# A change to a kernel

A Trainium2 kernel in raw Bass. Each change is traced through the code before it is run; then its result is given, and at the end why.

## The inputs

From the reference program:

~~~python
kernel_name = 'mk_adaln_ffn_d1_seqx_r8_8c658a'
~~~

The reference program's inputs, by name, type and shape:

~~~text
x: float32 [8, 128, 512]
condB_coeff: float32 [8]
mask_Bx4096x4096_ik1: int32 [8, 512, 512]
L0_cond_W: float32 [512, 512]
L0_cond_b: float32 [512]
L0_ffn_gate_w: float32 [16, 512]
L0_ffn_bias: float32 [16]
L0_ffn_Wg: float32 [16, 256, 512]
L0_ffn_Wu: float32 [16, 256, 512]
L0_ffn_Wd: float32 [16, 512, 256]
L0_ffn_Sg: float32 [256, 512]
L0_ffn_Su: float32 [256, 512]
L0_ffn_Sd: float32 [512, 256]
~~~

## The kernel

This version passes the check below. Parts that the changes do not touch are left out, as marked.

~~~python
from contextlib import ExitStack
import concourse.bass as bass
from concourse import mybir
F32 = mybir.dt.float32
F32R = mybir.dt.float32r
BF16 = mybir.dt.bfloat16
I32 = mybir.dt.int32
U32 = mybir.dt.uint32
ALU = mybir.AluOpType
ACT = mybir.ActivationFunctionType
AX_X = mybir.AxisListType.X
P = 128
LOG_P = 7
TOPK = 4
WORD_BITS = 24
AHEAD = 3
PAIR = 2
MARK = 64
def const_layout(E, n_slots):
    return {
        "ident": P, "before": P, "ones": P, "column": P, "slot": n_slots, "power": n_slots,
        "expert": E, "upto": E * E, "below": E * E, "run": E + 2, "token1": 1, "trash": 1,
    }
def adaln_ffn(nc, xT, x, coeff, mask, WT, bias_cond, gateT, bias_gate, WguT, WdT, SguT, SdT, consts, out):
    n_tiles = xT.shape[0]
    H = x.shape[2]
    KH = H // P
    E = gateT.shape[2]
    KI = WdT.shape[2]
    I = KI * P
    NT = n_tiles * P
    ROW = H + E
    MIN_SLOTS = TOPK * n_tiles
    MAX_SLOTS = MIN_SLOTS + E - 1
    NS = 2 * WORD_BITS
    assert MAX_SLOTS <= NS
    SH = n_tiles
    with ExitStack() as ctx:
        def sb(name, shape, dt=F32):
            return ctx.enter_context(nc.sbuf_tensor(name, shape, dt))
        def bank(name):
            return ctx.enter_context(nc.psum_tensor(name, [P, 512], F32))
        def sem(name):
            return ctx.enter_context(nc.semaphore(name))
        h_rows = nc.dram_tensor("h_rows", [NT, ROW], F32, kind="Internal").ap()
        raw_gu = [sb(f"raw_gu{i}", [P, KH, 2 * I]) for i in range(2)]
        raw_d = [sb(f"raw_d{i}", [P, KI, H]) for i in range(2)]
        gu_hi = sb("gu_hi", [P, 2, KH, 2 * I], F32R)
        gu_lo = sb("gu_lo", [P, 2, KH, 2 * I], F32R)
# ... lines 50 to 69 left out
        const, at = {}, 0
# ... lines 71 to 76 left out
        slot_b = sb("slot_b", [P, NS, E], BF16)
# ... lines 78 to 84 left out
        idxf = sb("idxf", [P, PAIR, 8])
        hot = sb("hot", [P, PAIR, E, TOPK])
        wsum = sb("wsum", [P, n_tiles])
        winv = sb("winv", [P, n_tiles])
        cw = sb("cw", [P, n_tiles, E])
        sel = sb("sel", [P, n_tiles, E], F32R)
        sel_all = sb("sel_all", [P, E], F32R)
        pos_i = sb("pos_i", [P, n_tiles * E], I32)
        sl_i = sb("sl_i", [P, n_tiles * E], I32)
        col_b = sb("col_b", [P, E, n_tiles], BF16)
        sl_f = sb("sl_f", [P, n_tiles, E])
        sl_b = sb("sl_b", [P, n_tiles, E], BF16)
        nt_i = sb("nt_i", [P, E], I32)
        nt_f = sb("nt_f", [P, E])
        end_f = sb("end_f", [P, E])
        base_f = sb("base_f", [P, E])
        active = sb("active", [P, E])
        active_e = sb("active_e", [P, E])
        rank = sb("rank", [P, E])
        last_run = sb("last_run", [P, 1])
        run_f = sb("run_f", [P, NS])
        run_i = sb("run_i", [1, NS], I32)
        run_odd = sb("run_odd", [1, NS], I32)
        first = sb("first", [P, NS])
        first_i = sb("first_i", [1, NS], I32)
        runs_f = sb("runs_f", [P, E + 2])
        runs_i = sb("runs_i", [1, E + 2], I32)
        words_f = sb("words_f", [P, 8])
        words = sb("words", [1, 8], I32)
        AV = sb("AV", [P, n_tiles, 2, NS, E], BF16)
        found = sb("found", [P, NS])
        pad = sb("pad", [P, NS])
        take_i = sb("take_i", [P, NS], U32)
        give_i = sb("give_i", [P, NS], U32)
        cw_row = sb("cw_row", [P, E])
        cw_col = sb("cw_col", [P, MAX_SLOTS])
        scratch = raw_mask[:].rearrange("p a b -> p (a b)")
        def part(start, *shape):
            n = 1
            for d in shape:
                n *= d
            v = scratch[:, start:start + n].bitcast(F32)
            return v.rearrange("p (a b) -> p a b", a=shape[0])
        ended = part(0, NS, E)
        ended_a = part(NS * E, NS, E)
        begun = part(2 * NS * E, NS, E)
        tri = part(3 * NS * E, E, E)
        at_run = part(3 * NS * E, E + 2, E)
        at = 3 * NS * E + (E + 2) * E
        B = [scratch[:, at + i * NT // 2:at + (i + 1) * NT // 2].bitcast(BF16).rearrange("p (c t) -> p c t", t=n_tiles)
             for i in range(2)]
        at += NT
        hot_e = scratch[:, at:at + NS * E // 2].bitcast(BF16).rearrange("p (s e) -> p s e", e=E)
        flags = part(at + NS * E // 2, 2, NS)
        ps_a = [bank(f"ps_a{i}") for i in range(2)]
        ps_b = [bank(f"ps_b{i}") for i in range(2)]
        ps_t = [bank(f"ps_t{i}") for i in range(2)]
        ps_z = bank("ps_z")
        ps_g = bank("ps_g")
        ps_gate = [ps_g, ps_z]
        PIECES = [slice(0, KH // 2), slice(KH // 2, KH)]
        (s_small, s_whi, s_wlo, s_xhi, s_xlo, s_sign, s_cond, s_h, s_hT, s_hThi, s_hTlo,
         s_gate, s_gwhi, s_gwlo, s_sig, s_cw, s_cwst, s_sel, s_pos, s_words, s_dve, s_B, s_list, s_idx,
         s_up, s_silu, s_zmul, s_zT, s_zhi, s_zlo, s_down, s_ysh, s_yex, s_trash,
         s_guhi, s_gulo, s_dhi, s_dlo, s_xgT, s_xghi, s_xglo, s_cwsel, s_scat, s_done, s_bias, s_eq, s_av, s_avp,
         s_ranked, s_hot) = [
            sem(n) for n in (
                "small whi wlo xhi xlo sign cond h hT hThi hTlo gate gwhi gwlo sig cw cwst sel pos "
                "words dve B list idx up silu zmul zT zhi zlo down ysh yex trash guhi gulo dhi dlo xgT xghi xglo "
                "cwsel scat done bias eq av avp ranked hot").split()]
        s_w = [sem(f"w{i}") for i in range(len(PIECES))]
        s_sw = [sem(f"sw{i}") for i in range(len(PIECES) + 1)]
        s_xT = [sem(f"xT{i}") for i in range(2)]
        s_hst = [sem(f"hst{i}") for i in range(2)]
        s_mask = [sem(f"mask{i}") for i in range(2)]
        s_xnat = [sem(f"xnat{i}") for i in range(2)]
        s_yst = [sem(f"yst{i}") for i in range(2)]
        s_rawgu = [sem(f"rawgu{i}") for i in range(2)]
        s_rawd = [sem(f"rawd{i}") for i in range(2)]
        s_gath = [sem(f"gath{i}") for i in range(AHEAD)]
        N_SMALL = 3
        N_SPLIT = 5
        SPLIT_SHARED = [3, 5, 7]
        SPLIT_AT = SH - 2
        ACT_AV, POOL_AV = range(0, n_tiles // 2), range(n_tiles // 2, n_tiles)
        lists_after = {3: range(0, 3), 4: range(3, 7), 5: range(7, 12), 6: range(12, E)}
        def slots(eng, inner, last):
            eng.wait_ge(s_words, 1)
            count = eng.value_load(words[0:1, 0:1], min_val=MIN_SLOTS, max_val=MAX_SLOTS)
            def step(s):
                if s + 1 < MIN_SLOTS:
                    inner(s)
                    step(s + 1)
                elif s + 1 == MAX_SLOTS:
                    last(s)
                else:
                    with eng.If(count > s + 1):
                        inner(s)
                        step(s + 1)
                    with eng.Else():
                        last(s)
            step(0)
        def flag_words(eng, kind):
            return [eng.value_load(words[0:1, 1 + 2 * kind + i:2 + 2 * kind + i], min_val=0, max_val=(1 << WORD_BITS) - 1)
                    for i in range(2)]
        def flag(pair, s):
            return (pair[s // WORD_BITS] >> (s % WORD_BITS)) & 1
        class Next:
            def __init__(self, eng):
                self.eng = eng
                eng.wait_ge(s_words, 1)
                self.word = flag_words(eng, 0)
                self.at = {}
            def look(self, s):
                run = self.eng.value_load(run_i[0:1, s:s + 1], min_val=0, max_val=E - 1)
                self.at[s] = (self.eng.snap(flag(self.word, s)), self.eng.snap(run & 1), run)
            def loads(self, s):
                return (((self.at[s][2] + 1) >> 1) + 1) * 16
            def branch(self, s, split, keep):
                is_next, odd, _ = self.at[s]
                with self.eng.If(is_next > 0):
                    with self.eng.If(odd > 0):
                        split(0)
                    with self.eng.Else():
                        split(1)
                with self.eng.Else():
                    keep()
            def split(self, s, done, counted, n, split):
                def keep():
                    self.eng.wait_ge(done, counted)
                    self.eng.sem_inc(done, n)
                self.branch(s, split, keep)
        block = ctx.enter_context(nc.Block())
        @block.sync
        def _(sp):
            def tile_in(t):
                if t >= 2:
                    sp.wait_ge(s_xhi, t - 1)
                    sp.wait_ge(s_xlo, t - 1)
                    sp.wait_ge(s_sign, t - 1)
                sp.dma_start(raw_xT[t % 2][:], xT[t]).then_inc(s_xT[t % 2], 16)
                sp.dma_start(raw_mask[:, t % 2, :], mask[t].rearrange("p k n -> p (k n)")).then_inc(s_mask[t % 2], 16)
            sp.dma_start(raw_xT[0][:], xT[0]).then_inc(s_xT[0], 16)
            for p, done in zip(PIECES, s_w):
                sp.dma_start(raw_gu[0][:, p], WT[:, p]).then_inc(done, 16)
            sp.dma_start(raw_mask[:, 0, :], mask[0].rearrange("p k n -> p (k n)")).then_inc(s_mask[0], 16)
            sp.dma_start(b_cond[:], bias_cond).then_inc(s_bias, 16)
            sp.dma_start(c_col[:], coeff).then_inc(s_bias, 16)
            tile_in(1)
            for dst, src in ((raw_gate[:], gateT), (b_gate[:], bias_gate), (k_all[:], consts)):
                sp.dma_start(dst, src).then_inc(s_small, 16)
            for t in range(n_tiles):
                if t + 2 < n_tiles:
                    tile_in(t + 2)
                if t in (1, 2):
                    p = PIECES[t - 1]
                    sp.dma_start(raw_gu[1][:, p], SguT[:, p]).then_inc(s_sw[t - 1], 16)
                if t == 3:
                    sp.dma_start(raw_d[1][:], SdT).then_inc(s_sw[2], 16)
# ... lines 244 to 246 left out
            sp.dma_start(h_rows.rearrange("(t p) c -> p t c", p=P)[:, :, H:ROW], cw[:]).then_inc(s_cwst, 16)
            def load(e1, i, raw, weights, done):
                sp.dma_start(raw[i][:], weights[bass.ds(e1 - 1, 1), :, :, :].rearrange("e p k n -> (e p) k n"))\
                    .then_inc(done[i], 16)
            def run_in(e1, i):
                load(e1, i, raw_gu, WguT, s_rawgu)
                load(e1, i, raw_d, WdT, s_rawd)
            def residual_in(m):
                sp.dma_start(x_nat[m % 2], x[m]).then_inc(s_xnat[m % 2], 16)
            def rows_out(m):
                sp.wait_ge(s_ysh, m + 1)
                sp.dma_start(out[m * P:(m + 1) * P, :], y[m % 2][:]).then_inc(s_yst[m % 2], 16)
                if m + 2 < SH:
                    residual_in(m + 2)
# ... lines 261 to 265 left out
            for m in range(3):
                rows_out(m)
            sp.wait_ge(s_words, 1)
            sp.wait_ge(s_whi, N_SPLIT)
            sp.wait_ge(s_wlo, N_SPLIT)
            for r in range(2):
                run_in(sp.value_load(runs_i[0:1, r:r + 1], min_val=1, max_val=E), r)
            for m in range(3, SH - 1):
                rows_out(m)
            def next_but_one(s, i, e1):
                sp.wait_ge(s_guhi, 2 * (s + 1))
                sp.wait_ge(s_gulo, 2 * (s + 1))
                load(e1, i, raw_gu, WguT, s_rawgu)
                sp.wait_ge(s_dhi, s + 1)
                sp.wait_ge(s_dlo, s + 1)
                load(e1, i, raw_d, WdT, s_rawd)
            def slot(s):
                with sp.If(sp.value_load(first_i[0:1, s:s + 1], min_val=0, max_val=1) > 0):
                    run = sp.value_load(run_i[0:1, s:s + 1], min_val=0, max_val=E - 1)
                    e1 = sp.value_load(runs_i[0:1, bass.ds(run + 2, 1)], min_val=0, max_val=E)
                    with sp.If(e1 > 0):
                        known = sp.value_load(runs_i[0:1, bass.ds(run + 2, 1)], min_val=1, max_val=E)
                        with sp.If((run & 1) > 0):
                            next_but_one(s, 1, known)
                        with sp.Else():
                            next_but_one(s, 0, known)
            def inner(s):
                slot(s)
                if s == 0:
                    rows_out(SH - 1)
            slots(sp, inner, lambda s: None)
            sp.wait_ge(s_done, 1)
        def gather(pool, s):
            if s >= AHEAD:
                pool.wait_ge(s_xgT, s - AHEAD + 1)
                pool.wait_ge(s_cwsel, s - AHEAD + 1)
            pool.indirect_dma_start(xg[s % AHEAD][:], None, h_rows, bass.IndirectOffsetOnAxis(ap=take_i[:, s:s + 1], axis=0))\
                .then_inc(s_gath[s % AHEAD], 16)
        @block.gpsimd
        def _(pool):
            for t in range(n_tiles):
                pool.wait_ge(s_mask[t % 2], 16 * (t // 2 + 1))
                if t >= 2:
                    pool.wait_ge(s_cond, t - 1)
                pool.tensor_scalar(sign[t % 2][:], raw_mask[:, t % 2, :], 2, -1, ALU.mult, ALU.add).then_inc(s_sign, 1)
            def experts_of_slots():
                pool.wait_ge(s_ranked, 2)
                pool.tensor_tensor(hot_e, begun, ended, ALU.subtract).then_inc(s_hot, 1)
            pool.wait_ge(s_small, 16 * N_SMALL)
            for t in POOL_AV:
                pool.wait_ge(s_eq, t + 1)
                pool.tensor_scalar(AV[:, t, 0], AV[:, t, 1], const["token1"], None, ALU.mult).then_inc(s_avp, 1)
            experts_of_slots()
            pool.wait_ge(s_idx, 2)
            for q in s_hst:
                pool.wait_ge(q, 16 * (n_tiles // 2))
            pool.wait_ge(s_cwst, 16)
            for s in range(AHEAD):
                gather(pool, s)
            pool.wait_ge(s_dhi, 1)
            pool.tensor_tensor(d_lo[:, 0], raw_d[0][:], d_hi[:, 0], ALU.subtract).then_inc(s_dlo, 1)
            def scatter(s):
                pool.wait_ge(s_yex, s + 1)
                if s == 0:
                    pool.wait_ge(s_trash, 16)
                    for i in range(2):
                        pool.wait_ge(s_yst[i], 16 * (SH // 2))
                if s:
                    pool.wait_ge(s_scat, 16 * s)
                pool.indirect_dma_start(out, bass.IndirectOffsetOnAxis(ap=give_i[:, s:s + 1], axis=0), y[s % 2][:], None,
                                        compute_op=ALU.add).then_inc(s_scat, 16)
            after = Next(pool)
            def d_low(s):
                after.split(s - 1, s_dlo, s, 1, lambda i: halves(pool, i, s))
            def halves(eng, i, s):
                eng.wait_ge(s_dhi, s + 1)
                eng.tensor_tensor(d_lo[:, i], raw_d[i][:], d_hi[:, i], ALU.subtract).then_inc(s_dlo, 1)
            def inner(s):
                if AHEAD <= s + 2 < MAX_SLOTS:
                    gather(pool, s + 2)
                if s:
                    d_low(s)
                after.look(s)
                if s >= 2:
                    scatter(s - 2)
            def last(s):
                d_low(s)
                scatter(s - 2)
                scatter(s - 1)
                scatter(s)
                if s + 1 < MAX_SLOTS:
                    pool.wait_ge(s_gath[(s + 1) % AHEAD], 16 * ((s + 1) // AHEAD + 1))
                pool.wait_ge(s_scat, 16 * (s + 1))
                pool.sem_inc(s_done, 1)
            slots(pool, inner, last)
        @block.scalar
        def _(act):
            def high_of(dst, src):
                act.copy(dst, src).then_inc(s_whi, 1)
            def x_hi(t):
                if t >= n_tiles:
                    return
                act.wait_ge(s_xT[t % 2], 16 * (t // 2 + 1))
                if t >= 2:
                    act.wait_ge(s_cond, t - 1)
                act.copy(xT_hi[t % 2][:], raw_xT[t % 2][:]).then_inc(s_xhi, 1)
            x_hi(0)
            for p, done in zip(PIECES, s_w):
                act.wait_ge(done, 16)
                high_of(gu_hi[:, 0, p], raw_gu[0][:, p])
            x_hi(1)
            act.wait_ge(s_small, 16 * N_SMALL)
            act.copy(gate_hi[:], raw_gate[:]).then_inc(s_gwhi, 1)
            for t in range(n_tiles + 1):
# ... lines 380 to 383 left out
                if t in SPLIT_SHARED[:2]:
                    n = SPLIT_SHARED.index(t)
                    act.wait_ge(s_sw[n], 16)
                    high_of(gu_hi[:, 1, PIECES[n]], raw_gu[1][:, PIECES[n]])
                if t == SPLIT_SHARED[2]:
                    act.wait_ge(s_sw[2], 16)
                    high_of(d_hi[:, 1], raw_d[1][:])
                if t >= PAIR + 1 and t % PAIR or t == n_tiles:
                    j = (t - PAIR) // PAIR
                    act.wait_ge(s_gate, PAIR * (j + 1))
                    at = slice(PAIR * j, PAIR * (j + 1))
                    act.activation(scores[:, at], ps_gate[j % 2][:, at.start * E:at.stop * E], ACT.Sigmoid).then_inc(s_sig, 1)
            def silu_of(m):
                act.wait_ge(s_up, m + 1)
                if m >= 2:
                    act.wait_ge(s_zT, m - 1)
                act.activation(silu[m % 2][:], ps_a[m % 2][:, 0:I], ACT.Silu).then_inc(s_silu, 1)
            def zT_hi_of(m):
                act.wait_ge(s_zT, m + 1)
                if m >= 2:
                    act.wait_ge(s_down, m - 1)
                act.copy(zT_hi[m % 2][:], ps_z[:, 0:I]).then_inc(s_zhi, 1)
            for m in range(SH):
                silu_of(m)
                if m:
                    zT_hi_of(m - 1)
                if m == 1:
                    for t in ACT_AV:
                        act.wait_ge(s_eq, t + 1)
                        act.activation(AV[:, t, 0], AV[:, t, 1], ACT.Copy, scale=const["token1"]).then_inc(s_av, 1)
                if m == SPLIT_AT:
                    act.wait_ge(s_rawgu[0], 16)
                    for p in PIECES:
                        act.copy(gu_hi[:, 0, p], raw_gu[0][:, p]).then_inc(s_guhi, 1)
                    act.wait_ge(s_rawd[0], 16)
                    act.copy(d_hi[:, 0], raw_d[0][:]).then_inc(s_dhi, 1)
            def row_hi(s):
                act.wait_ge(s_xgT, s + 1)
                act.wait_ge(s_up, SH + s - 1)
                act.copy(xT_hi[s % 2][:], ps_t[s % 2][:]).then_inc(s_xghi, 1)
            def weighted(s):
                act.wait_ge(s_down, SH + s + 1)
                act.wait_ge(s_cwsel, s + 1)
                if s < 2:
                    act.wait_ge(s_yst[s % 2], 16 * (SH // 2))
                else:
                    act.wait_ge(s_scat, 16 * (s - 1))
                act.activation(y[s % 2][:], ps_b[s % 2][:], ACT.Copy, scale=cw_col[:, s:s + 1]).then_inc(s_yex, 1)
            row_hi(0)
            after = Next(act)
            def d_high(s):
                def split(i):
                    act.wait_ge(s_rawd[i], after.loads(s - 1))
                    act.wait_ge(s_down, SH + s - 1)
                    act.copy(d_hi[:, i], raw_d[i][:]).then_inc(s_dhi, 1)
                after.split(s - 1, s_dhi, s, 1, split)
            def high(s):
                def others():
                    zT_hi_of(SH + s - 1)
                    if s >= 2:
                        weighted(s - 2)
                def split(i):
                    act.wait_ge(s_rawgu[i], after.loads(s))
                    act.wait_ge(s_up, SH + s)
                    act.copy(gu_hi[:, i, PIECES[0]], raw_gu[i][:, PIECES[0]]).then_inc(s_guhi, 1)
                    others()
                    act.copy(gu_hi[:, i, PIECES[1]], raw_gu[i][:, PIECES[1]]).then_inc(s_guhi, 1)
                    row_hi(s + 1)
                def keep():
                    act.wait_ge(s_guhi, 2 * (s + 1))
                    act.sem_inc(s_guhi, 2)
                    others()
                    row_hi(s + 1)
                after.branch(s, split, keep)
            def inner(s):
                if s:
                    d_high(s)
                high(s)
                after.look(s + 1)
                silu_of(SH + s)
            def last(s):
                d_high(s)
                zT_hi_of(SH + s - 1)
                weighted(s - 2)
                silu_of(SH + s)
                weighted(s - 1)
                zT_hi_of(SH + s)
                weighted(s)
# ... lines 472 to 474 left out
        def _(dve):
            step = [0]
            def link(ins):
                step[0] += 1
                ins.then_inc(s_dve, 1)
            def linked():
                dve.wait_ge(s_dve, step[0])
            def chain(ins):
                link(ins)
                linked()
            def x_lo(t):
                if t >= n_tiles:
                    return
                dve.wait_ge(s_xhi, t + 1)
                if t >= 2:
                    dve.wait_ge(s_cond, t - 1)
                dve.tensor_tensor(xT_lo[t % 2][:], raw_xT[t % 2][:], xT_hi[t % 2][:], ALU.subtract).then_inc(s_xlo, 1)
            split = [0]
            def low_of(dst, src, high):
                split[0] += 1
                dve.wait_ge(s_whi, split[0])
                dve.tensor_tensor(dst, src, high, ALU.subtract).then_inc(s_wlo, 1)
            def route(j):
                tiles = range(PAIR * j, PAIR * (j + 1))
# ... lines 499 to 515 left out
                with nc.allow_low_precision(reason="0 and 1"):
                    dve.tensor_reduce(sel[:, at], hot[:], AX_X, ALU.add).then_inc(s_sel, 1)
                dve.wait_ge(s_sel, j + 1)
                for t in tiles:
                    dve.scalar_tensor_tensor(cw[:, t], sel[:, t].bitcast(F32), wsum[:, t:t + 1], scores[:, t],
                                             ALU.mult, ALU.mult).then_inc(s_cw, 1)
            x_lo(0)
            for p in PIECES:
                low_of(gu_lo[:, 0, p], raw_gu[0][:, p], gu_hi[:, 0, p])
            x_lo(1)
            dve.wait_ge(s_gwhi, 1)
            dve.tensor_tensor(gate_lo[:], raw_gate[:], gate_hi[:], ALU.subtract).then_inc(s_gwlo, 1)
            link(dve.tensor_copy(before_r[:], const["before"]))
            link(dve.tensor_copy(ones_r[:], const["ones"]))
            link(dve.tensor_copy(column_b[:], const["column"].unsqueeze(2).broadcast_to([P, P, n_tiles])))
            link(dve.tensor_scalar(slot_b[:], const["slot"].unsqueeze(2).broadcast_to([P, NS, E]), float(MARK), None, ALU.add))
            dve.wait_ge(s_bias, 32)
            for t in range(n_tiles + 1):
                if t < n_tiles:
# ... lines 535 to 538 left out
                    dve.scalar_tensor_tensor(h_nat[t % 2][:], ps_b[t % 2][:], c_col[:, t:t + 1], b_cond[:],
                                             ALU.mult, ALU.add).then_inc(s_h, 1)
                    dve.wait_ge(s_h, 2 * t + 1)
                    dve.tensor_tensor(h_nat[t % 2][:], h_nat[t % 2][:], ps_a[t % 2][:], ALU.add).then_inc(s_h, 1)
                x_lo(t + 2)
                if t:
                    dve.wait_ge(s_hThi, t)
                    dve.tensor_tensor(hT_lo[:, t - 1], ps_t[(t - 1) % 2][:], hT_hi[:, t - 1], ALU.subtract).then_inc(s_hTlo, 1)
                if t in SPLIT_SHARED[:2]:
                    p = PIECES[SPLIT_SHARED.index(t)]
# ... lines 549 to 554 left out
            with nc.allow_low_precision(reason="counts up to the number of tiles"):
                dve.tensor_reduce(sel_all[:], sel[:].bitcast(F32).rearrange("p t e -> p e t"), AX_X, ALU.add).then_inc(s_sel, 1)
            dve.wait_ge(s_sign, n_tiles)
            def zmul(m):
                dve.wait_ge(s_silu, m + 1)
                dve.tensor_tensor(silu[m % 2][:], silu[m % 2][:], ps_a[m % 2][:, I:2 * I], ALU.mult).then_inc(s_zmul, 1)
            def zT_lo_of(m):
                dve.wait_ge(s_zhi, m + 1)
                if m >= 2:
                    dve.wait_ge(s_down, m - 1)
                dve.tensor_tensor(zT_lo[m % 2][:], ps_z[:, 0:I], zT_hi[m % 2][:], ALU.subtract).then_inc(s_zlo, 1)
            def shared_out(m):
                dve.wait_ge(s_down, m + 1)
                dve.wait_ge(s_xnat[m % 2], 16 * (m // 2 + 1))
                dve.wait_ge(s_hst[m % 2], 16 * (n_tiles // 2))
                if m >= 2:
                    dve.wait_ge(s_yst[m % 2], 16 * (m // 2))
                dve.tensor_tensor(y[m % 2][:], x_nat[m % 2], ps_b[m % 2][:], ALU.add).then_inc(s_ysh, 1)
            def counts():
                dve.wait_ge(s_pos, 1)
                pos, many = ps_g[:, 0:n_tiles * E], ps_g[:, n_tiles * E:n_tiles * E + E]
                link(dve.tensor_copy(pos_i[:], pos))
                chain(dve.tensor_scalar(nt_i[:], many, float(P - 1), None, ALU.add))
                link(dve.tensor_scalar(sl_i[:], pos_i[:], LOG_P, None, ALU.arith_shift_right))
                chain(dve.tensor_scalar(nt_i[:], nt_i[:], LOG_P, None, ALU.arith_shift_right))
                link(dve.tensor_scalar(pos_i[:], pos_i[:], P - 1, None, ALU.bitwise_and))
                chain(dve.tensor_copy(nt_f[:], nt_i[:]))
                link(dve.tensor_copy(sl_f[:], sl_i[:]))
                link(dve.tensor_copy(col_b[:].rearrange("p e t -> p t e"), pos_i[:].rearrange("p (t e) -> p t e", e=E)))
                chain(dve.tensor_tensor(tri, nt_f[:].unsqueeze(1).broadcast_to(by_e), upto, ALU.mult))
                link(dve.tensor_scalar(active[:], nt_f[:], 1.0, None, ALU.min))
                chain(dve.tensor_reduce(end_f[:], tri, AX_X, ALU.add))
                chain(dve.tensor_tensor(base_f[:], end_f[:], nt_f[:], ALU.subtract))
                chain(dve.tensor_tensor(sl_f[:], sl_f[:], base_f[:].unsqueeze(1).broadcast_to([P, n_tiles, E]), ALU.add))
                chain(dve.scalar_tensor_tensor(sl_b[:], sel[:].bitcast(F32), float(MARK), sl_f[:], ALU.mult, ALU.add))
            by_e, by_s, by_r = [P, E, E], [P, NS, E], [P, E + 2, E]
            upto = const["upto"].rearrange("p (a b) -> p a b", a=E)
            below = const["below"].rearrange("p (a b) -> p a b", a=E)
            def rank_runs():
                chain(dve.tensor_tensor(tri, active[:].unsqueeze(1).broadcast_to(by_e), below, ALU.mult))
                for at_slot, bound in ((ended, end_f), (begun, base_f)):
                    dve.tensor_tensor(at_slot, const["slot"].unsqueeze(2).broadcast_to(by_s),
                                      bound[:].unsqueeze(1).broadcast_to(by_s), ALU.is_ge).then_inc(s_ranked, 1)
                dve.wait_ge(s_ranked, 1)
                link(dve.tensor_reduce(rank[:], tri, AX_X, ALU.add))
                link(dve.tensor_tensor(ended_a, ended, active[:].unsqueeze(1).broadcast_to(by_s), ALU.mult))
                link(dve.tensor_tensor(active_e[:], active[:], const["expert"], ALU.mult))
                linked()
            def name_runs():
                link(dve.tensor_tensor(active_e[:], active_e[:], active[:], ALU.add))
                link(dve.tensor_reduce(run_f[:], ended_a, AX_X, ALU.add))
                link(dve.tensor_tensor(at_run, rank[:].unsqueeze(1).broadcast_to(by_r),
                                       const["run"].unsqueeze(2).broadcast_to(by_r), ALU.is_equal))
                link(dve.scalar_tensor_tensor(last_run[:], active[:, E - 1:E], -1.0, rank[:, E - 1:E], ALU.add, ALU.add))
                linked()
                link(dve.tensor_tensor(at_run, at_run, active_e[:].unsqueeze(1).broadcast_to(by_r), ALU.mult))
                link(dve.memset(first[:, 0:1], 1.0))
                link(dve.tensor_tensor(first[:, 1:NS], run_f[:, 1:NS], run_f[:, 0:NS - 1], ALU.not_equal))
                link(dve.tensor_copy(run_i[:], run_f[0:1, :]))
                linked()
                link(dve.tensor_reduce(runs_f[:], at_run, AX_X, ALU.add))
                link(dve.tensor_scalar(run_odd[:], run_i[:], 1, None, ALU.bitwise_and))
                link(dve.tensor_copy(first_i[:], first[0:1, :]))
                link(dve.tensor_scalar(flags[:, 0, :], run_f[:], last_run[:, 0:1], None, ALU.is_lt))
                linked()
            def pack_words():
                link(dve.tensor_copy(runs_i[:], runs_f[0:1, :]))
                link(dve.tensor_tensor(flags[:, 0, :], flags[:, 0, :], first[:], ALU.mult))
                link(dve.tensor_copy(flags[0:1, 1, :], run_odd[:]))
                linked()
                chain(dve.tensor_tensor(flags[0:1], flags[0:1], const["power"][0:1].unsqueeze(1).broadcast_to([1, 2, NS]), ALU.mult))
                link(dve.tensor_copy(words_f[0:1, 0:1], end_f[0:1, E - 1:E]))
                chain(dve.tensor_reduce(words_f[0:1, 1:5], flags[0:1].rearrange("p k (w b) -> p (k w) b", w=2), AX_X, ALU.add))
                dve.tensor_copy(words[0:1, 0:5], words_f[0:1, 0:5]).then_inc(s_words, 1)
            def chosen():
                for t in range(n_tiles):
                    dve.tensor_tensor(AV[:, t, 1], sl_b[:, t].unsqueeze(1).broadcast_to(by_s), slot_b[:], ALU.is_equal)\
                        .then_inc(s_eq, 1)
            def tile_numbers():
                for t in range(n_tiles):
                    if t in ACT_AV:
                        dve.wait_ge(s_av, t + 1)
                    else:
                        dve.wait_ge(s_avp, POOL_AV.index(t) + 1)
                    dve.wait_ge(s_eq, t + 1)
                    last = dve.tensor_scalar(AV[:, t, 1], AV[:, t, 1], float(t), None, ALU.mult)
                    last.then_inc(s_eq, 1)
            def columns(*experts):
                for e in experts:
                    if e >= 2:
                        dve.wait_ge(s_list, e - 1)
                    dve.tensor_tensor(B[e % 2], column_b[:], col_b[:, e, :].unsqueeze(1).broadcast_to([P, P, n_tiles]),
                                      ALU.is_equal).then_inc(s_B, 1)
            def indices():
                dve.wait_ge(s_list, E)
                chain(dve.tensor_copy(pad[:], ps_g[:, 0:NS]))
                chain(dve.scalar_tensor_tensor(found[:], ps_g[:, NS:2 * NS], float(P), pad[:], ALU.mult, ALU.add))
                link(dve.tensor_scalar(pad[:], found[:], 0.0, const["trash"], ALU.is_equal, ALU.mult))
                chain(dve.tensor_scalar(found[:], found[:], -1.0, None, ALU.add))
                dve.tensor_scalar(take_i[:], found[:], 0.0, None, ALU.max).then_inc(s_idx, 1)
                dve.tensor_tensor(give_i[:], found[:], pad[:], ALU.add).then_inc(s_idx, 1)
            for m in range(SH):
                zmul(m)
                if m:
                    zT_lo_of(m - 1)
                if m >= 2:
                    shared_out(m - 2)
                if m == 0:
                    counts()
                if m == 1:
                    chosen()
                if m == 2:
                    columns(0, 1)
                    tile_numbers()
                if m == 3:
                    columns(2)
                    rank_runs()
                    columns(3)
                if m == 4:
                    columns(4)
                    name_runs()
                    columns(5, 6)
                    pack_words()
                if m == 5:
                    columns(*range(7, 12))
                if m == 6:
                    columns(*range(12, E))
                    indices()
                if m == SPLIT_AT:
                    for n, p in enumerate(PIECES):
                        dve.wait_ge(s_guhi, n + 1)
                        dve.tensor_tensor(gu_lo[:, 0, p], raw_gu[0][:, p], gu_hi[:, 0, p], ALU.subtract).then_inc(s_gulo, 1)
            def row_lo(s):
                dve.wait_ge(s_gath[s % AHEAD], 16 * (s // AHEAD + 1))
                if s:
                    dve.wait_ge(s_cwsel, s)
                dve.tensor_tensor_reduce(cw_row[:], xg[s % AHEAD][:, H:ROW], hot_e[:, s, :], 1.0, 0.0, ALU.mult, ALU.add,
                                         cw_col[:, s:s + 1]).then_inc(s_cwsel, 1)
                dve.wait_ge(s_xghi, s + 1)
                dve.wait_ge(s_up, SH + s - 1)
                dve.tensor_tensor(xT_lo[s % 2][:], ps_t[s % 2][:], xT_hi[s % 2][:], ALU.subtract).then_inc(s_xglo, 1)
            shared_out(SH - 2)
            dve.wait_ge(s_hot, 1)
            row_lo(0)
            after = Next(dve)
            def low(s):
                def piece(i, n):
                    dve.wait_ge(s_guhi, 2 * (s + 1) + n + 1)
                    p = PIECES[n]
                    dve.tensor_tensor(gu_lo[:, i, p], raw_gu[i][:, p], gu_hi[:, i, p], ALU.subtract).then_inc(s_gulo, 1)
                def split(i):
                    dve.wait_ge(s_up, SH + s)
                    piece(i, 0)
                    zT_lo_of(SH + s - 1)
                    piece(i, 1)
                    row_lo(s + 1)
                def keep():
                    dve.wait_ge(s_gulo, 2 * (s + 1))
                    dve.sem_inc(s_gulo, 2)
                    zT_lo_of(SH + s - 1)
                    row_lo(s + 1)
                after.branch(s, split, keep)
            def inner(s):
                low(s)
                after.look(s + 1)
                zmul(SH + s)
                if s == 0:
                    shared_out(SH - 1)
            def last(s):
                zT_lo_of(SH + s - 1)
                zmul(SH + s)
                zT_lo_of(SH + s)
# ... lines 727 to 729 left out
        def _(pe):
            def product(dst, pairs, which=None):
                n = len(pairs)
                for i in which or range(n):
                    lhs, rhs = pairs[i]
                    last = pe.matmul(dst, lhs, rhs, start=(i == 0), stop=(i == n - 1))
                return last
            def three(lhi, llo, rhi, rlo, chunks):
                return [(lhs[:, k], rhs(k)) for lhs, rhs in ((lhi, rhi), (lhi, rlo), (llo, rhi)) for k in range(chunks)]
            def fixed(w, *at):
                return lambda k: w[(slice(None),) + at + (k,)]
# ... lines 741 to 757 left out
            def turn(t):
                pe.wait_ge(s_h, 2 * (t + 1))
                pe.wait_ge(s_small, 16 * N_SMALL)
                if t >= 2:
                    pe.wait_ge(s_hTlo, t - 1)
                for k in range(KH):
                    last = pe.transpose(ps_t[t % 2][:, k * P:(k + 1) * P], h_nat[t % 2][:, k * P:(k + 1) * P], const["ident"])
                last.then_inc(s_hT, 1)
            def gate(t):
                pe.wait_ge(s_hThi, t + 1)
                pe.wait_ge(s_hTlo, t + 1)
                pe.wait_ge(s_gwlo, 1)
                j = t // PAIR
                if j >= 2:
                    pe.wait_ge(s_sig, j - 1)
                product(ps_gate[j % 2][:, t * E:(t + 1) * E], three(hT_hi[:, t], hT_lo[:, t], fixed(gate_hi), fixed(gate_lo), KH))\
                    .then_inc(s_gate, 1)
# ... lines 775 to 781 left out
            UP = 3 * KH
            THIRDS = [range(0, UP // 3), range(UP // 3, 2 * UP // 3), range(2 * UP // 3, UP)]
            def up_pairs(m, gh, gl):
                if m < SH:
                    return three(hT_hi[:, m], hT_lo[:, m], gh, gl, KH)
                i = m % 2
                return three(xT_hi[i], xT_lo[i], gh, gl, KH)
            def up(m, pairs, part):
                if part == 0 and m >= 2:
                    pe.wait_ge(s_zmul, m - 1)
                last = product(ps_a[m % 2][:], pairs, THIRDS[part])
                if part == 2:
                    last.then_inc(s_up, 1)
            def turn_z(m):
                pe.wait_ge(s_zmul, m + 1)
                if m == 0:
                    pe.wait_ge(s_sig, n_tiles // PAIR)
                if m:
                    pe.wait_ge(s_zlo, m)
                for k in range(KI):
                    last = pe.transpose(ps_z[:, k * P:(k + 1) * P], silu[m % 2][:, k * P:(k + 1) * P], const["ident"])
                last.then_inc(s_zT, 1)
            def down(m, dh, dl):
                s = m - SH
                pe.wait_ge(s_zhi, m + 1)
                if s >= 0:
                    pe.wait_ge(s_dhi, s + 1)
                if 2 <= m < SH + 2:
                    pe.wait_ge(s_ysh, m - 1)
# ... lines 811 to 814 left out
                if s >= 0:
                    pe.wait_ge(s_dlo, s + 1)
                product(ps_b[m % 2][:], pairs, range(KI, 2 * KI))
                pe.wait_ge(s_zlo, m + 1)
                product(ps_b[m % 2][:], pairs, range(2 * KI, 3 * KI)).then_inc(s_down, 1)
            def positions():
                pe.wait_ge(s_sel, n_tiles // PAIR + 1)
                pe.wait_ge(s_sig, n_tiles // PAIR)
                flat = sel[:].rearrange("p t e -> p (t e)")
                for t in range(n_tiles - 1):
                    n = n_tiles - 1 - t
                    pe.matmul(ps_g[:, (t + 1) * E:n_tiles * E], ones_r[:], sel[:, t:t + 1, :].broadcast_to([P, n, E]),
                              start=(t == 0), stop=False, skip_group_check=True)
                pe.matmul(ps_g[:, 0:n_tiles * E], before_r[:], flat, start=False, stop=True, skip_group_check=True)
                pe.matmul(ps_g[:, n_tiles * E:n_tiles * E + E], ones_r[:], sel_all[:], start=True, stop=True,
                          skip_group_check=True).then_inc(s_pos, 1)
            def make_list(e):
                pe.wait_ge(s_B, e + 1)
                pe.wait_ge(s_eq, 2 * n_tiles)
                for t in range(n_tiles):
                    last = pe.matmul(ps_g[:, 0:2 * NS], B[e % 2][:, :, t], AV[:, t, :, :, e],
                                     start=(e == 0 and t == 0), stop=(e == E - 1 and t == n_tiles - 1))
                last.then_inc(s_list, 1)
            def turn_rows(s):
                pe.wait_ge(s_gath[s % AHEAD], 16 * (s // AHEAD + 1))
                if s >= 2:
                    pe.wait_ge(s_xglo, s - 1)
                for k in range(KH):
                    last = pe.transpose(ps_t[s % 2][:, k * P:(k + 1) * P], xg[s % AHEAD][:, k * P:(k + 1) * P], const["ident"])
                last.then_inc(s_xgT, 1)
            pe.wait_ge(s_h, 2 * n_tiles)
            pe.wait_ge(s_hTlo, n_tiles)
            pe.wait_ge(s_whi, N_SPLIT)
            pe.wait_ge(s_wlo, N_SPLIT)
            sh_gu = (fixed(gu_hi, 1), fixed(gu_lo, 1))
            sh_d = (fixed(d_hi, 1), fixed(d_lo, 1))
            for m in range(SH):
# ... lines 852 to 854 left out
                    turn_z(m - 1)
                up(m, pairs, 1)
                if m == 0:
                    positions()
                up(m, pairs, 2)
                if m:
                    down(m - 1, *sh_d)
                for e in lists_after.get(m, ()):
                    make_list(e)
            turn_rows(0)
            pe.wait_ge(s_words, 1)
            odd_words = flag_words(pe, 1)
            def run_weights(s):
                odd = flag(odd_words, s)
                g = pe.snap(odd * (KH * 2 * I), min_val=0, max_val=KH * 2 * I)
                d = pe.snap(odd * (KI * H), min_val=0, max_val=KI * H)
                def moving(w, base, n):
                    flat = w[:].rearrange("p w k n -> p (w k n)")
                    return lambda k: flat[:, bass.ds(base + k * n, n)]
                return ((moving(gu_hi, g, 2 * I), moving(gu_lo, g, 2 * I)), (moving(d_hi, d, H), moving(d_lo, d, H)))
            d_of = {-1: sh_d}
            def begin(s):
                gu_w, d_of[s] = run_weights(s)
                m = SH + s
                pairs = up_pairs(m, *gu_w)
                pe.wait_ge(s_guhi, 2 * (s + 1))
                pe.wait_ge(s_xghi, s + 1)
                up(m, pairs, 0)
                turn_z(m - 1)
                pe.wait_ge(s_gulo, 2 * (s + 1))
                up(m, pairs, 1)
                def finish():
                    pe.wait_ge(s_xglo, s + 1)
                    up(m, pairs, 2)
                    down(m - 1, *d_of[s - 1])
                return finish
            def inner(s):
                finish = begin(s)
                turn_rows(s + 1)
                finish()
            def last(s):
                begin(s)()
                turn_z(SH + s)
                down(SH + s, *d_of[s])
            slots(pe, inner, last)
def kernel(x, condB_coeff, mask_Bx4096x4096_ik1, L0_cond_W, L0_cond_b, L0_ffn_gate_w, L0_ffn_bias,
# ... lines 901 to 904 left out
    def rows(a):
        a = np.asarray(a)
        a = a.reshape(*a.shape[:-2], a.shape[-2] // P, P, a.shape[-1])
        return np.ascontiguousarray(np.swapaxes(a, -3, -2))
    def turned(a):
        return rows(np.swapaxes(np.asarray(a), -1, -2))
    def spread(a):
        return np.ascontiguousarray(np.broadcast_to(np.asarray(a), (P, a.shape[0])))
    def constants(E, n_tokens):
        i, n = np.arange(P), 2 * WORD_BITS
        e = np.arange(E)
        row = {
            "ident": i[:, None] == i, "before": i[:, None] < i, "ones": np.ones((P, P)), "column": i,
            "slot": np.arange(n), "power": 2.0 ** (np.arange(n) % WORD_BITS), "expert": e,
            "upto": (e[None] <= e[:, None]).ravel(), "below": (e[None] < e[:, None]).ravel(),
            "run": np.arange(E + 2), "token1": i[:, None] + 1, "trash": n_tokens + 1 + i[:, None],
        }
        return np.concatenate([np.broadcast_to(row[k], (P, w)).astype(np.float32)
                               for k, w in const_layout(E, n).items()], axis=1)
# ... lines 924 to 939 left out
    args = [nc.dram_tensor(n, a.shape, mybir.dt.from_np(a.dtype), kind="ExternalInput").ap() for n, a in arrays.items()]
    n_tokens, H = x.shape[0] * x.shape[1], x.shape[2]
    out = nc.dram_tensor("out", (n_tokens + P, H), F32, kind="ExternalOutput").ap()
# ... lines 943 to 946 left out
~~~

## The check

Each version is built for the chip and then run in the instruction-level simulator with its race detector on. The run must end, and the outputs must be finite and agree with the reference within bounds. A version can fail by a data race, a semaphore race, a deadlock, NaN or inf, wrong values, a read of memory that it has not written, or a refusal by the build. The simulator fills memory that was never written with NaN and refuses most reads of bytes that still belong to an earlier tile.

## Change 1, to the kernel above

~~~diff
--- before.py
+++ after.py
@@ -99,6 +99,9 @@
         end_f = sb("end_f", [P, E])
         base_f = sb("base_f", [P, E])
         active = sb("active", [P, E])
+        active_b = sb("active_b", [P, E], BF16)
+        ends = sb("ends", [P, E], BF16)
+        bases = sb("bases", [P, E], BF16)
         active_e = sb("active_e", [P, E])
         rank = sb("rank", [P, E])
         last_run = sb("last_run", [P, 1])
@@ -125,9 +128,8 @@
                 n *= d
             v = scratch[:, start:start + n].bitcast(F32)
             return v.rearrange("p (a b) -> p a b", a=shape[0])
-        ended = part(0, NS, E)
-        ended_a = part(NS * E, NS, E)
-        begun = part(2 * NS * E, NS, E)
+        ended, ended_a, begun = [
+            scratch[:, i * NS * E:i * NS * E + NS * E // 2].bitcast(BF16).rearrange("p (s e) -> p s e", e=E) for i in range(3)]
         tri = part(3 * NS * E, E, E)
         at_run = part(3 * NS * E, E + 2, E)
         at = 3 * NS * E + (E + 2) * E
@@ -146,12 +148,12 @@
         (s_small, s_whi, s_wlo, s_xhi, s_xlo, s_sign, s_cond, s_h, s_hT, s_hThi, s_hTlo,
          s_gate, s_gwhi, s_gwlo, s_sig, s_cw, s_cwst, s_sel, s_pos, s_words, s_dve, s_B, s_list, s_idx,
          s_up, s_silu, s_zmul, s_zT, s_zhi, s_zlo, s_down, s_ysh, s_yex, s_trash,
-         s_guhi, s_gulo, s_dhi, s_dlo, s_xgT, s_xghi, s_xglo, s_cwsel, s_scat, s_done, s_bias, s_eq, s_av, s_avp,
+         s_guhi, s_gulo, s_dhi, s_dlo, s_xgT, s_xghi, s_xglo, s_cwsel, s_scat, s_done, s_bias, s_eq, s_av, s_avp, s_firstlo,
          s_ranked, s_hot) = [
             sem(n) for n in (
                 "small whi wlo xhi xlo sign cond h hT hThi hTlo gate gwhi gwlo sig cw cwst sel pos "
                 "words dve B list idx up silu zmul zT zhi zlo down ysh yex trash guhi gulo dhi dlo xgT xghi xglo "
-                "cwsel scat done bias eq av avp ranked hot").split()]
+                "cwsel scat done bias eq av avp firstlo ranked hot").split()]
         s_w = [sem(f"w{i}") for i in range(len(PIECES))]
         s_sw = [sem(f"sw{i}") for i in range(len(PIECES) + 1)]
         s_xT = [sem(f"xT{i}") for i in range(2)]
@@ -166,8 +168,8 @@
         N_SPLIT = 5
         SPLIT_SHARED = [3, 5, 7]
         SPLIT_AT = SH - 2
-        ACT_AV, POOL_AV = range(0, n_tiles // 2), range(n_tiles // 2, n_tiles)
-        lists_after = {3: range(0, 3), 4: range(3, 7), 5: range(7, 12), 6: range(12, E)}
+        ACT_AV, POOL_AV = range(0, n_tiles // 2), range(n_tiles - 1, n_tiles)
+        lists_after = {3: range(0, 2), 4: range(2, 4), 5: range(4, 10), 6: range(10, E)}
         def slots(eng, inner, last):
             eng.wait_ge(s_words, 1)
             count = eng.value_load(words[0:1, 0:1], min_val=MIN_SLOTS, max_val=MAX_SLOTS)
@@ -275,6 +277,8 @@
             def next_but_one(s, i, e1):
                 sp.wait_ge(s_guhi, 2 * (s + 1))
                 sp.wait_ge(s_gulo, 2 * (s + 1))
+                if s == 0:
+                    sp.wait_ge(s_firstlo, 1)
                 load(e1, i, raw_gu, WguT, s_rawgu)
                 sp.wait_ge(s_dhi, s + 1)
                 sp.wait_ge(s_dlo, s + 1)
@@ -295,6 +299,10 @@
                     rows_out(SH - 1)
             slots(sp, inner, lambda s: None)
             sp.wait_ge(s_done, 1)
+        def first_run_low(eng, n, done, by):
+            eng.wait_ge(s_guhi, n + 1)
+            p = PIECES[n]
+            eng.tensor_tensor(gu_lo[:, 0, p], raw_gu[0][:, p], gu_hi[:, 0, p], ALU.subtract).then_inc(done, by)
         def gather(pool, s):
             if s >= AHEAD:
                 pool.wait_ge(s_xgT, s - AHEAD + 1)
@@ -316,6 +324,7 @@
                 pool.wait_ge(s_eq, t + 1)
                 pool.tensor_scalar(AV[:, t, 0], AV[:, t, 1], const["token1"], None, ALU.mult).then_inc(s_avp, 1)
             experts_of_slots()
+            first_run_low(pool, 0, s_firstlo, 1)
             pool.wait_ge(s_idx, 2)
             for q in s_hst:
                 pool.wait_ge(q, 16 * (n_tiles // 2))
@@ -404,9 +413,9 @@
                     act.wait_ge(s_down, m - 1)
                 act.copy(zT_hi[m % 2][:], ps_z[:, 0:I]).then_inc(s_zhi, 1)
             for m in range(SH):
-                silu_of(m)
                 if m:
                     zT_hi_of(m - 1)
+                silu_of(m)
                 if m == 1:
                     for t in ACT_AV:
                         act.wait_ge(s_eq, t + 1)
@@ -591,13 +600,16 @@
             upto = const["upto"].rearrange("p (a b) -> p a b", a=E)
             below = const["below"].rearrange("p (a b) -> p a b", a=E)
             def rank_runs():
+                link(dve.tensor_scalar(ends[:], end_f[:], float(MARK), None, ALU.add))
+                link(dve.tensor_scalar(bases[:], base_f[:], float(MARK), None, ALU.add))
+                link(dve.tensor_copy(active_b[:], active[:]))
                 chain(dve.tensor_tensor(tri, active[:].unsqueeze(1).broadcast_to(by_e), below, ALU.mult))
-                for at_slot, bound in ((ended, end_f), (begun, base_f)):
-                    dve.tensor_tensor(at_slot, const["slot"].unsqueeze(2).broadcast_to(by_s),
-                                      bound[:].unsqueeze(1).broadcast_to(by_s), ALU.is_ge).then_inc(s_ranked, 1)
+                for at_slot, bound in ((ended, ends), (begun, bases)):
+                    dve.tensor_tensor(at_slot, slot_b[:], bound[:].unsqueeze(1).broadcast_to(by_s), ALU.is_ge)\
+                        .then_inc(s_ranked, 1)
                 dve.wait_ge(s_ranked, 1)
                 link(dve.tensor_reduce(rank[:], tri, AX_X, ALU.add))
-                link(dve.tensor_tensor(ended_a, ended, active[:].unsqueeze(1).broadcast_to(by_s), ALU.mult))
+                link(dve.tensor_tensor(ended_a, ended, active_b[:].unsqueeze(1).broadcast_to(by_s), ALU.mult))
                 link(dve.tensor_tensor(active_e[:], active[:], const["expert"], ALU.mult))
                 linked()
             def name_runs():
@@ -631,12 +643,16 @@
                     dve.tensor_tensor(AV[:, t, 1], sl_b[:, t].unsqueeze(1).broadcast_to(by_s), slot_b[:], ALU.is_equal)\
                         .then_inc(s_eq, 1)
             def tile_numbers():
-                for t in range(n_tiles):
+                others = [t for t in range(n_tiles) if t not in ACT_AV and t not in POOL_AV]
+                dve.wait_ge(s_eq, n_tiles)
+                for t in others:
+                    link(dve.tensor_scalar(AV[:, t, 0], AV[:, t, 1], const["token1"], None, ALU.mult))
+                linked()
+                for t in (*others, *ACT_AV, *POOL_AV):
                     if t in ACT_AV:
-                        dve.wait_ge(s_av, t + 1)
-                    else:
+                        dve.wait_ge(s_av, ACT_AV.index(t) + 1)
+                    if t in POOL_AV:
                         dve.wait_ge(s_avp, POOL_AV.index(t) + 1)
-                    dve.wait_ge(s_eq, t + 1)
                     last = dve.tensor_scalar(AV[:, t, 1], AV[:, t, 1], float(t), None, ALU.mult)
                     last.then_inc(s_eq, 1)
             def columns(*experts):
@@ -654,9 +670,9 @@
                 dve.tensor_scalar(take_i[:], found[:], 0.0, None, ALU.max).then_inc(s_idx, 1)
                 dve.tensor_tensor(give_i[:], found[:], pad[:], ALU.add).then_inc(s_idx, 1)
             for m in range(SH):
-                zmul(m)
                 if m:
                     zT_lo_of(m - 1)
+                zmul(m)
                 if m >= 2:
                     shared_out(m - 2)
                 if m == 0:
@@ -667,23 +683,19 @@
                     columns(0, 1)
                     tile_numbers()
                 if m == 3:
-                    columns(2)
                     rank_runs()
-                    columns(3)
+                    columns(2, 3)
                 if m == 4:
-                    columns(4)
                     name_runs()
-                    columns(5, 6)
+                    columns(4, 5)
                     pack_words()
                 if m == 5:
-                    columns(*range(7, 12))
+                    columns(*range(6, 12))
                 if m == 6:
                     columns(*range(12, E))
                     indices()
                 if m == SPLIT_AT:
-                    for n, p in enumerate(PIECES):
-                        dve.wait_ge(s_guhi, n + 1)
-                        dve.tensor_tensor(gu_lo[:, 0, p], raw_gu[0][:, p], gu_hi[:, 0, p], ALU.subtract).then_inc(s_gulo, 1)
+                    first_run_low(dve, 1, s_gulo, 2)
             def row_lo(s):
                 dve.wait_ge(s_gath[s % AHEAD], 16 * (s // AHEAD + 1))
                 if s:
@@ -864,6 +876,7 @@
             turn_rows(0)
             pe.wait_ge(s_words, 1)
             odd_words = flag_words(pe, 1)
+            pe.wait_ge(s_firstlo, 1)
             def run_weights(s):
                 odd = flag(odd_words, s)
                 g = pe.snap(odd * (KH * 2 * I), min_val=0, max_val=KH * 2 * I)
~~~

### Trace

1. The diff in order.
 - New bf16 tensors `active_b`, `ends`, `bases`, each `[P, E]`.
 - `ended`, `ended_a`, `begun` become bf16 views in scratch, each at `i * NS * E`.
 - New semaphore `s_firstlo`.
 - `POOL_AV` shrinks to the last tile; `lists_after` is redistributed.
 - SP's `next_but_one` gains a wait on `s_firstlo` at `s == 0`.
 - New `first_run_low`: Pool does piece 0 of `gu_lo[:, 0]`, DVE does piece 1 with `s_gulo` += 2.
 - ACT puts `zT_hi_of(m - 1)` before `silu_of(m)`; DVE puts `zT_lo_of(m - 1)` before `zmul(m)`.
 - `rank_runs` compares in bf16; `tile_numbers` makes some `AV[:, t, 0]` on DVE.
 - `columns` calls move; PE waits on `s_firstlo` before the slots.

2. Names and views. The tuple ends `s_av, s_avp, s_firstlo, s_ranked, s_hot` and the string ends `avp firstlo ranked hot`, so the handles line up. Each new view takes `NS * E // 2` 4-byte words, which are NS*E bf16 elements, as `s e` needs. View i starts at word i*NS*E and uses half its old room; `tri` still starts at 3*NS*E. No overlap appears.

3. Are the bf16 values exact? `slot_b` is slot+64, so 64 to 111 with NS = 48. `ends` and `bases` are `end_f` and `base_f` plus 64; the kernel asserts MAX_SLOTS <= 48, so they are at most 112. Integers up to 256 are exact in bf16. Both sides carry the same offset, so `is_ge` gives the old answer. `ended_a` holds 0 or 1, and `tensor_reduce(run_f[:], ended_a, ...)` writes F32. `hot_e` was bf16 already and holds a difference of 0s and 1s.

4. Who writes `ends`, `bases`, `active_b` before they are read? Three `link` calls are followed by `chain(...tri...)`, whose `linked()` waits for every counted step, these three included. The Trainium skill warns that DRAIN does not make a same-engine read-after-write safe; the semaphore here does. Their sources `end_f`, `base_f`, `active` were finished by the chains in `counts`. `slot_b` was linked long before. `ended_a` reads `ended` after `wait_ge(s_ranked, 1)`, and Pool reads both after 2. The order holds.

5. `tile_numbers`, with n_tiles = 8 (SPLIT_SHARED reaches 7, SPLIT_AT = 6). ACT_AV = 0..3, POOL_AV = 7, others = 4, 5, 6. `chosen` raises `s_eq` to 8 and DVE waits for 8. It then links three products into `AV[:, 4..6, 0]` and waits. Is an in-place scale of `AV[:, t, 1]` possible before its token product has read it? Tiles 4..6 are behind `linked()`; tiles 0..3 wait `s_av` 1..4; tile 7 waits `s_avp` 1, which Pool raises after `s_eq` 8. The removed per-tile `s_eq` waits are covered by the wait for 8. `make_list` waits for 16, reached only after all eight scales, and those follow every token product. Closed.

6. Does the ACT/DVE reorder make a cycle? The opening of PE's loop body is left out; the printed part shows `turn_z(m - 1)` before `up(m, pairs, 1)`.
 - m = 1: `turn_z(0)` needs `s_zmul` 1, which DVE gave at m = 0. ACT `zT_hi_of(0)` needs `s_zT` 1, then `silu_of(1)` needs `s_up` 2, which PE reaches without a wait on that silu. DVE: `zT_lo_of(0)` needs `s_zhi` 1, then `zmul(1)` needs `s_silu` 2. `down(0)` then finds zhi and zlo 1.
 - m = 4: `turn_z(3)` needs `s_zmul` 4 and `s_zlo` 3, both from DVE m = 3. `up(4)` part 0 needs `s_zmul` 3. `zT_hi_of(3)` needs `s_down` 2. No wait points forward.
 - m = 7: `zT_hi_of(6)` needs `s_down` 5, given at PE m = 5. The tail `zT_hi_of(7)` still sits in `others()` of slot 0 and its low half in `low(0)`.
 Buffers: `silu_of(m)` keeps `s_zT` m-1; `turn_z(m)` keeps `s_zlo` m; the next `ps_a` write keeps `s_zmul`. The DVE read of `ps_z` follows `s_zhi`, so the two readers of that bank do not meet.

7. Lists against columns, since `columns(e)` waits `s_list >= e - 1`.
 - DVE m = 3: columns 2, 3 need lists 1, 2; PE makes lists 0, 1 in m = 3 after `down(2)`, which needs `s_zlo` 3 (DVE m = 3, earlier) and `s_ysh` 1 (DVE m = 2).
 - DVE m = 4: columns 4, 5 need 3, 4; PE m = 4 makes e = 2, 3, whose columns came at DVE m = 3.
 - DVE m = 5: columns 6..11 need up to 10; PE m = 5 makes e = 4..9, the count reaching 10. Lists 4, 5 have columns from DVE m = 4, and 6..9 alternate with this loop.
 - DVE m = 6: column 12 needs 11; PE m = 6 makes e = 10 onward, with columns 10, 11 ready. `indices` needs E.
 Every threshold is met by a list in the same PE trip, whose up and down inputs DVE gave earlier in that trip or in the trips before. No cycle.

8. `first_run_low` on Pool: it waits `s_guhi` 1. ACT raises this at m = 6 after `s_rawgu[0]` 16. SP starts that load after `s_words` (DVE m = 4) and rows 0..2, whose last needs `s_ysh` 3 from `shared_out(2)` at DVE m = 4. Pool's stop at this wait delays the gathers and what follows them on Pool, and ACT up to m = 6 needs none of that. DVE piece 1 needs `s_guhi` 2, the second ACT copy. No cycle.

9. Does Pool's write to `gu_lo[:, 0]` race with the conditioning readers of W's low half? SP loads only after `s_whi` and `s_wlo` reach N_SPLIT, so the old DVE writes are finished. ACT at m = 6 has waited on `s_up` of FFN products that PE issues after the conditioning phase; the Trainium skill states matmuls complete in program order. So `s_guhi` carries those reads to Pool. The operands are in SBUF, and Pool already makes `d_lo` from the same kinds of F32 and F32R operands.

10. `s_gulo` now jumps to 2 when piece 1 is done and says nothing of piece 0. PE: `pe.wait_ge(s_firstlo, 1)` stands before any slot. SP: could a reload of `raw_gu[0]` overtake Pool's read? Slot 0 is `first` by the memset to 1.0 and is run 0, so the first reload of buffer 0 is at s = 0, where `sp.wait_ge(s_firstlo, 1)` stands. Later DVE writes to `gu_lo[:, 0]` follow `s_up` of PE products that came after its wait. Later `s_gulo` thresholds 2(s+1) start from 2 as before, all from DVE.

11. Is `.then_inc(s_gulo, 2)` on a Vector instruction legal? The Trainium skill's overview says compute semaphores increment by 1. The passing code adds 2 only by `sem_inc`. Whether an engine instruction may carry 2 is not settled by a printed line; it remains a residual doubt about the builder, not a traced fault. Storage grows by only a few bytes per partition.

12. Weighing: no race, cycle or wrong value came out. The riskiest new access is Pool's piece 0 of `gu_lo[:, 0]` beside an `s_gulo` that no longer covers it; `pe.wait_ge(s_firstlo, 1)` and SP's wait at `s == 0` close it. The doubt in step 11 would show at build. The forecast is that the version passes.

Verdict before the run: it passes the check (chance of passing: 88 in 100).

### Result

The version passed the check.

## Why change 1 passed

A near version failed with a semaphore race:

~~~text
SemaphoreRace: DVE (I-13620) increments semaphore 135:gulo from 2 to 3 and is not ordered after PE (I-17569)'s wait for it >= 2, which can be met by Pool (I-4335) (incremented it to 1) and also by this update: on hardware the wait may pass after either.
~~~

From that version to this one:

~~~diff
--- before.py
+++ after.py
@@ -149,10 +149,10 @@
          s_gate, s_gwhi, s_gwlo, s_sig, s_cw, s_cwst, s_sel, s_pos, s_words, s_dve, s_B, s_list, s_idx,
          s_up, s_silu, s_zmul, s_zT, s_zhi, s_zlo, s_down, s_ysh, s_yex, s_trash,
-         s_guhi, s_gulo, s_dhi, s_dlo, s_xgT, s_xghi, s_xglo, s_cwsel, s_scat, s_done, s_bias, s_eq, s_av, s_avp,
+         s_guhi, s_gulo, s_dhi, s_dlo, s_xgT, s_xghi, s_xglo, s_cwsel, s_scat, s_done, s_bias, s_eq, s_av, s_avp, s_firstlo,
          s_ranked, s_hot) = [
             sem(n) for n in (
                 "small whi wlo xhi xlo sign cond h hT hThi hTlo gate gwhi gwlo sig cw cwst sel pos "
                 "words dve B list idx up silu zmul zT zhi zlo down ysh yex trash guhi gulo dhi dlo xgT xghi xglo "
-                "cwsel scat done bias eq av avp ranked hot").split()]
+                "cwsel scat done bias eq av avp firstlo ranked hot").split()]
         s_w = [sem(f"w{i}") for i in range(len(PIECES))]
         s_sw = [sem(f"sw{i}") for i in range(len(PIECES) + 1)]
@@ -278,4 +278,6 @@
                 sp.wait_ge(s_guhi, 2 * (s + 1))
                 sp.wait_ge(s_gulo, 2 * (s + 1))
+                if s == 0:
+                    sp.wait_ge(s_firstlo, 1)
                 load(e1, i, raw_gu, WguT, s_rawgu)
                 sp.wait_ge(s_dhi, s + 1)
@@ -298,8 +300,8 @@
             slots(sp, inner, lambda s: None)
             sp.wait_ge(s_done, 1)
-        def first_run_low(eng, n):
+        def first_run_low(eng, n, done, by):
             eng.wait_ge(s_guhi, n + 1)
             p = PIECES[n]
-            eng.tensor_tensor(gu_lo[:, 0, p], raw_gu[0][:, p], gu_hi[:, 0, p], ALU.subtract).then_inc(s_gulo, 1)
+            eng.tensor_tensor(gu_lo[:, 0, p], raw_gu[0][:, p], gu_hi[:, 0, p], ALU.subtract).then_inc(done, by)
         def gather(pool, s):
             if s >= AHEAD:
@@ -323,5 +325,5 @@
                 pool.tensor_scalar(AV[:, t, 0], AV[:, t, 1], const["token1"], None, ALU.mult).then_inc(s_avp, 1)
             experts_of_slots()
-            first_run_low(pool, 0)
+            first_run_low(pool, 0, s_firstlo, 1)
             pool.wait_ge(s_idx, 2)
             for q in s_hst:
@@ -694,5 +696,5 @@
                     indices()
                 if m == SPLIT_AT:
-                    first_run_low(dve, 1)
+                    first_run_low(dve, 1, s_gulo, 2)
             def row_lo(s):
                 dve.wait_ge(s_gath[s % AHEAD], 16 * (s // AHEAD + 1))
@@ -875,4 +877,5 @@
             pe.wait_ge(s_words, 1)
             odd_words = flag_words(pe, 1)
+            pe.wait_ge(s_firstlo, 1)
             def run_weights(s):
                 odd = flag(odd_words, s)
~~~

The place most easily broken is the first run's low half. It is now written by two engines, Pool for piece 0 and DVE for piece 1, while PE and SP wait on counts of `s_gulo`.

In the near version both called `.then_inc(s_gulo, 1)`. The message shows Pool (I-4335) taking gulo to 1 and a DVE instruction taking it from 2 to 3, while PE's wait for >= 2 could be met by either. The count 2 was made of two engines' increments, and DVE's next increment was ordered neither after PE's wait nor after Pool's increment. The 2-to-3 step fits `piece(i, 0)` of a split at slot 0, which adds 1 after `dve.wait_ge(s_up, SH + s)`, a wait that PE meets before it begins slot 0; a keep's `dve.sem_inc(s_gulo, 2)` would take the count from 2 to 4.

In this version `first_run_low(dve, 1, s_gulo, 2)` makes the first two counts DVE's alone. Piece 0 has its own semaphore, `first_run_low(pool, 0, s_firstlo, 1)`. `pe.wait_ge(s_firstlo, 1)` before the slots, and `sp.wait_ge(s_firstlo, 1)` before the first reload of `raw_gu[0]`, restore the cover that `s_gulo` no longer gives for Pool's write and read.

The rule comes from the message: a wait must not be one that a contribution from another engine and a later increment, ordered neither after the wait nor after that contribution, can both meet.

The trace in hindsight. The forecast was right. Step 10 decided it: it saw that `s_gulo` "says nothing of piece 0" and found both waits on `s_firstlo`. It did not name the mixed-engine count that the near run failed by; it noted only that later thresholds are "all from DVE", which is the property that matters. Step 11's open doubt, an increment of 2 on a Vector instruction, is settled for build and simulator: both accept it. On a chip it is not run. Step 6 rested partly on the left-out opening of PE's loop body, said so, and guessed that nothing hides there; the pass shows no cycle in the simulator. The recounts hold: 48 slots plus 64 gives at most 112, `s_eq` reaches 16, and the list thresholds fit the new split.

To carry over. When work counted by one semaphore is divided between two engines, check for each wait whether its count mixes increments of both, and whether a later increment is ordered after that wait or after the increments it counts. If one part gets its own semaphore, check that every reader of the data and every reuse of its source is ordered after that part, for example by a wait on it, or on something that comes after such a wait on another engine.
